# A change to a kernel

A Trainium2 kernel in Tile. Each change is traced through the code before it is run; then its result is given, and at the end why.

## The kernel

This version passes the check below. Parts that the changes do not touch are left out, as marked.

~~~python
import math
from contextlib import ExitStack
import concourse.bass as bass
import concourse.tile as tile
from concourse import mybir
from concourse.bass import ds
from concourse.masks import make_identity
from concourse._compat import with_exitstack
F32 = mybir.dt.float32
BF16 = mybir.dt.bfloat16
I32 = mybir.dt.int32
AF = mybir.ActivationFunctionType
ALU = mybir.AluOpType
AX = mybir.AxisListType
PSUM = bass.MemoryType.PSUM
DRAM = bass.MemoryType.DRAM
P = 128
KS = 19
NO_NODE = 1 << 20
MASKED = -1.0e30
FLOOR = -1.0e29
# ... lines 22 to 27 stand in the diff
def node_ranges(n: int, mean: float) -> list[tuple[int, int]]:
    wander = math.sqrt(mean - 1.0) / mean**1.5
    out = []
    for k in range(n):
# ... lines 32 to 38 stand in the diff
    tc: tile.TileContext,
    x: bass.AP,
    src: bass.AP,
    dst: bass.AP,
    edge_type: bass.AP,
    w_rel: bass.AP,
    w_root: bass.AP,
    bias: bass.AP,
    wv: bass.AP,
    bv: bass.AP,
    wq: bass.AP,
    bq: bass.AP,
    wk: bass.AP,
    bk: bass.AP,
    out: bass.AP,
):
    nc = tc.nc
    N, D = x.shape
    E = src.shape[0]
    L, R = w_rel.shape[0], w_rel.shape[1]
    KH = D // P
    NT = -(-N // P)
    BP = -(-E // (P * KS))
    EP = BP * KS
    NB = P * BP
    HX = D + 1
    groups = [list(range(g, min(g + 4, NT))) for g in range(0, NT, 4)]
    def rows(t: int) -> int:
        return min(P, N - t * P)
    consts = ctx.enter_context(tc.tile_pool(name="consts", bufs=1))
    dram = ctx.enter_context(tc.tile_pool(name="dram", bufs=1, space=DRAM))
    accp = ctx.enter_context(tc.tile_pool(name="accp", bufs=1))
    ident = consts.tile([P, P], F32)
    make_identity(nc, ident)
    iota_n = consts.tile([P, P], F32)
    nc.gpsimd.iota(iota_n, pattern=[[1, P]], base=0, channel_multiplier=0,
                   allow_small_or_imprecise_dtypes=True)
    eps = consts.tile([P, 1], F32)
    nc.vector.memset(eps, EPS)
    etab = dram.tile([NB + P, 3 * KS], I32)
    xr = dram.tile([N, R * D], F32)
    hx = dram.tile([N, HX], F32)
# ... lines 81 to 84 left out
    with tc.tile_pool(name="prep", bufs=1) as prep, \
            tc.tile_pool(name="prep_ps", bufs=1, space=PSUM) as prep_ps:
# ... lines 87 to 118 left out
        ends = prep.tile([P, NT], F32)
        up = prep.tile([P, BP], F32)
        down = prep.tile([P, BP], F32)
        for t_, base, step, n, mult in ((begins, 0, P, NT, 0), (ends, P, P, NT, 0),
                                        (up, 1, 1, BP, BP), (down, NB, -1, BP, -BP)):
# ... lines 124 to 154 left out
    def windows(body):
        nc.vector.tensor_copy(first, first0)
        with tc.For_i(0, span, P):
            with tc.tile_pool(name="ewp", bufs=4) as ewp:
                for t in range(NT):
                    at = nc.sync.value_load(first[0:1, t:t + 1], min_val=0, max_val=NB)
# ... lines 161 to 167 left out
    def gather(to: bass.AP, table: bass.AP, index: bass.AP):
        nc.gpsimd.indirect_dma_start(
            out=to, out_offset=None, in_=table,
            in_offset=bass.IndirectOffsetOnAxis(ap=index, axis=0))
    by_edge = [P, KS, P]
    nodes_b = iota_n.unsqueeze(1).to_broadcast(by_edge)
    def load_x(pool, ts: list[int]):
        xt = pool.tile([P, 4, D], F32, name="xt")
# ... lines 176 to 184 left out
    def normalized(pool, xt: bass.AP, n: int):
        mv = pool.tile([P, 4, 2], F32, name="mv")
        for i in range(n):
            st = pool.tile([P, 6], F32, name="st")
            nc.vector.bn_stats(st, xt[:, i, :])
            nc.vector.bn_aggr(mv[:, i, :], st)
        rstd = pool.tile([P, 4], F32, name="rstd")
# ... lines 192 to 198 left out
    def relu_t(pool, ps_pool, a: bass.AP):
        pt = ps_pool.tile([P, KH, P], F32, name="pt", bufs=2)
# ... lines 201 to 205 left out
    with tc.tile_pool(name="weights", bufs=2) as wp:
        def load_weights(l: int):
            wr = wp.tile([P, KH, R, D], F32, name="wr")
# ... lines 209 to 211 left out
            wo = wp.tile([P, KH, D], F32, name="wo")
            nc.sync.dma_start(wo, w_root[l].rearrange("(k p) e -> p k e", p=P))
            bb = wp.tile([P, D], F32, name="bb")
            nc.sync.dma_start(bb, rows_bcast(bias[l], D))
            return wr, wo, bb
        def transform(pool, ps_pool, t: int, ht: bass.AP, weights):
            wr, wo, bb = weights
            xs = pool.tile([P, R * D], F32, name="xs")
            for g in range(R // 2):
# ... lines 221 to 224 left out
                to = xs[:, 2 * g * D:(2 * g + 2) * D]
# ... lines 226 to 230 left out
            po = ps_pool.tile([P, D], F32, name="po", bufs=2)
# ... lines 232 to 234 left out
        weights = load_weights(0)
        with tc.tile_pool(name="tw", bufs=3) as tw, \
                tc.tile_pool(name="tps", bufs=2, space=PSUM) as tps:
            for ts in groups:
                xt = load_x(tw, ts)
# ... lines 240 to 242 left out
        for l in range(L):
            if l + 1 < L:
                weights = load_weights(l + 1)
            with tc.tile_pool(name="sw", bufs=2) as sw, \
                    tc.tile_pool(name="sps", bufs=2, space=PSUM) as sps:
# ... lines 248 to 260 left out
            if l + 1 < L:
                with tc.tile_pool(name="tw", bufs=3) as tw, \
                        tc.tile_pool(name="tps", bufs=2, space=PSUM) as tps:
                    for t in range(NT):
                        transform(tw, tps, t, relu_t(tw, tps, acc[:, t, :]), weights)
    att = ctx.enter_context(tc.tile_pool(name="att", bufs=1))
    wv_s = att.tile([P, KH, D], F32)
    nc.sync.dma_start(wv_s, wv.rearrange("(k p) e -> p k e", p=P))
    bv_s = att.tile([P, D], F32)
    wq_s = att.tile([P, D], F32)
    wk_s = att.tile([P, D], F32)
    for to, of in ((bv_s, bv), (wq_s, wq), (wk_s, wk)):
        nc.sync.dma_start(to, rows_bcast(of, D))
    bq_s = att.tile([P, 1], F32)
    bk_s = att.tile([P, 1], F32)
    for to, of in ((bq_s, bq), (bk_s, bk)):
        nc.sync.dma_start(to, rows_bcast(of, 1))
    k_n = att.tile([P, NT], F32)
# ... lines 279 to 284 left out
    with tc.tile_pool(name="hw", bufs=3) as hw, \
            tc.tile_pool(name="hps", bufs=2, space=PSUM) as hps:
        for ts in groups:
            xt = load_x(hw, ts)
# ... lines 289 to 292 left out
            for i, t in enumerate(ts):
# ... lines 294 to 298 left out
                row = hw.tile([P, HX], F32, name="row")
                nc.vector.tensor_add(row[:, :D], ps, bv_s)
                scr = hw.tile([P, D], F32, name="scr")
                qk = hw.tile([P, 2], F32, name="qk")
# ... lines 303 to 308 left out
    with tc.tile_pool(name="aw", bufs=2) as aw, \
            tc.tile_pool(name="aps", bufs=2, space=PSUM) as aps:
        chunks = [list(range(g, min(g + 4, KS))) for g in range(0, KS, 4)]
        def attend(t: int, ew, local):
# ... lines 313 to 315 left out
            qm = aw.tile(by_edge, F32, name="qm")
# ... lines 317 to 322 left out
            for js in chunks:
                pq = aps.tile([P, 4, P], F32, name="pq", bufs=3)
# ... lines 325 to 332 left out
            sm = aw.tile([P, 5], F32, name="sm")
            top, new, neg, corr, part = (sm[:, i:i + 1] for i in range(5))
# ... lines 335 to 342 left out
            po = aps.tile([P, D], F32, name="po")
            for js in chunks:
# ... lines 345 to 347 left out
                ex = aw.tile([P, 4, P], F32, name="ex", bufs=3)
                if js[0] % 8:
                    nc.scalar.copy(ex[:, :len(js), :], pe[:, :len(js), :])
                else:
                    nc.vector.tensor_copy(ex[:, :len(js), :], pe[:, :len(js), :])
                for i, j in enumerate(js):
                    nc.tensor.matmul(po, ex[:, i, :], rows_e[:, j, :D],
                                     start=(j == 0), stop=(j == KS - 1))
            v = val[:, t, :]
            nc.vector.scalar_tensor_tensor(v, v, corr, po, op0=ALU.mult, op1=ALU.add)
        windows(attend)
    nc.vector.tensor_scalar_max(s_n, s_n, 1e-30)
    nc.vector.reciprocal(s_n, s_n)
    for ts in groups:
        for t in ts:
            nc.vector.scalar_tensor_tensor(val[:, t, :], val[:, t, :], s_n[:, t:t + 1],
                                           acc[:, t, :], op0=ALU.mult, op1=ALU.add)
# ... lines 365 to 372 left out
def kernel_body(
# ... lines 374 to 381 left out
    bias: bass.AP,
    wv: bass.AP,
    bv: bass.AP,
    wq: bass.AP,
    bq: bass.AP,
    wk: bass.AP,
    bk: bass.AP,
    out: bass.AP,
):
    nc = tc.nc
    N, D = x.shape
    E = src.shape[0]
    L, R = w_rel.shape[0], w_rel.shape[1]
    KH = D // P
    HX = D + 1
# ... lines 397 to 409 stand in the diff
    def rows(t: int) -> int:
        return min(P, N - t * P)
    keep = ctx.enter_context(tc.tile_pool(name="keep", bufs=1))
    dram = ctx.enter_context(tc.tile_pool(name="tables", bufs=1, space=DRAM))
    ident = keep.tile([P, P], F32)
    make_identity(nc, ident)
    eps = keep.tile([P, 1], F32)
    nc.vector.memset(eps, EPS)
    tab = [dram.tile([N + P, 3 * D], BF16, name=f"tab{i}") for i in range(L)]
    hx = dram.tile([N + P, HX], F32, name="hx")
    xa = dram.tile([N + P, D], F32, name="xa")
    src_t = keep.tile([P, NB * P], I32)
    seg = keep.tile([P, NC], F32)
    seg_p = keep.tile([P, NW], F32)
    loc = keep.tile([P, NC], F32)
    loc_p = keep.tile([P, NW], F32)
    base = keep.tile([1, NW], F32)
    base_i = keep.tile([1, NW], I32)
    last_i = keep.tile([P, 1], I32)
# ... lines 429 to 436 stand in the diff
            s = prep.tile([P, NB, P], I32, name=name)
            nb = NC // P
            full = (E - shift) // P - nb * P
            rest = (E - shift) - (nb * P + full) * P
            nc.gpsimd.memset(s[:, nb, :], fill)
            at = a.offset + shift
            eng.dma_start(s[:, :nb, :], bass.AP(
                tensor=a.tensor, offset=at, ap=[[P, P], [P * P, nb], [1, P]]))
            eng.dma_start(s[:full, nb, :], bass.AP(
                tensor=a.tensor, offset=at + nb * P * P, ap=[[P, full], [1, P]]))
            eng.dma_start(s[full:full + 1, nb, :rest], bass.AP(
                tensor=a.tensor, offset=at + (nb * P + full) * P, ap=[[P, 1], [1, rest]]))
            return s.rearrange("p b j -> p (b j)")
        dst_r = load_edges("dst_r", dst, NO_NODE, 0, nc.sync)
        typ_r = load_edges("typ_r", edge_type, 0, 0, nc.scalar)
        nxt_r = load_edges("nxt_r", dst, NO_NODE, 1, nc.sync)
        src_r = load_edges("src_r", src, 0, 0, nc.scalar)
        seg_f = prep.tile([P, NB * P], F32)
        nc.vector.scalar_tensor_tensor(seg_f, dst_r, float(R), typ_r, op0=ALU.mult, op1=ALU.add)
        dst_f = prep.tile([P, NB * P], F32)
        nc.vector.tensor_copy(dst_f, dst_r)
        src_f = prep.tile([P, NB * P], F32)
        nc.scalar.copy(src_f, src_r)
        def turned(name: str, a: bass.AP, to: bass.AP | None = None):
            if to is None:
                to = prep.tile([P, NB * P], F32, name=name)
            for g in range(0, NB, 4):
                n = min(4, NB - g)
                pt = prep_ps.tile([P, 4, P], F32, name="turn", bufs=3)
                for i in range(n):
                    nc.tensor.transpose(pt[:, i, :], a[:, (g + i) * P:(g + i + 1) * P], ident)
                nc.vector.tensor_copy(to[:, g * P:(g + n) * P],
                                      pt[:, :n, :].rearrange("p b e -> p (b e)"))
            return to
        dst_t = turned("dst_t", dst_f)
        seg_t = turned("seg_t", seg_f)
        turned("src_t", src_f, src_t)
        front = prep.tile([1, NW], F32)
# ... lines 475 to 484 stand in the diff
        b_ps = prep_ps.tile([P, NW], F32)
        nc.tensor.matmul(b_ps, ones, base, start=True, stop=True)
        base_b = prep.tile([P, NW], F32)
        nc.vector.tensor_copy(base_b, b_ps)
        seg_b = prep.tile([P, NW], F32)
# ... lines 490 to 496 stand in the diff
                nc.gpsimd.memset(lows[n][:, k:k + 1], float(R * lo))
                nc.gpsimd.memset(wides[n][:, k:k + 1], float(R * (hi - lo)))
        over = prep.tile([P, NC], F32)
        for (at, l_v, n), (_, d_v, _), (_, sg_v, _), (_, st_v, _), (_, o_v, _) in zip(
                by_window(loc), by_window(dst_t), by_window(seg), by_window(seg_t),
                by_window(over)):
            shape = [P, at.stop - at.start, n]
            nc.vector.tensor_tensor(l_v, d_v, base_b[:, at].unsqueeze(2).to_broadcast(shape),
                                    ALU.subtract)
            nc.vector.tensor_tensor(sg_v, st_v, seg_b[:, at].unsqueeze(2).to_broadcast(shape),
                                    ALU.subtract)
            nc.vector.tensor_tensor(sg_v, sg_v, lows[n].unsqueeze(1).to_broadcast(shape),
                                    ALU.subtract)
            nc.vector.tensor_tensor(o_v, sg_v, wides[n].unsqueeze(1).to_broadcast(shape),
# ... lines 511 to 523 stand in the diff
        nc.vector.tensor_scalar(scr[:, :full], seg[:, :full], -1.0, -0.5,
                                op0=ALU.mult, op1=ALU.add)
        nc.vector.tensor_reduce(viol[:, 1:2], scr[:, :full], AX.X, ALU.max)
        if rest:
            nc.vector.tensor_copy(viol[:rest, 2:3], over[:rest, full:full + 1])
            nc.vector.tensor_scalar(viol[:rest, 3:4], seg[:rest, full:full + 1], -1.0, -0.5,
                                    op0=ALU.mult, op1=ALU.add)
# ... lines 531 to 536 stand in the diff
        nc.vector.tensor_scalar_add(viol[0:1, 5:6], viol[0:1, 5:6], 0.5)
        nc.vector.tensor_sub(row[:, :NW - 1], base[:, 1:], base[:, :NW - 1])
        nc.vector.tensor_reduce(viol[0:1, 6:7], row[:, :NW - 1], AX.X, ALU.max)
        nc.vector.tensor_scalar_add(viol[0:1, 6:7], viol[0:1, 6:7], -(P + 0.5))
# ... lines 541 to 547 stand in the diff
        bad = prep.tile([P, 1], F32)
        nc.vector.tensor_reduce(bad, viol, AX.X, ALU.max)
        bad_ps = prep_ps.tile([P, P], F32)
        nc.tensor.transpose(bad_ps, bad.to_broadcast([P, P]), ident)
        bad_m = prep.tile([1, 1], F32)
        nc.vector.tensor_reduce(bad_m, bad_ps[0:1, :], AX.X, ALU.max)
        bad_f = prep.tile([1, 1], F32)
        nc.vector.tensor_single_scalar(bad_f, bad_m, 0.0, op=ALU.is_ge)
        nc.vector.tensor_copy(bad_i, bad_f)
        lane = prep.tile([P, 1], F32)
        nc.gpsimd.iota(lane, pattern=[[0, 1]], base=0, channel_multiplier=1,
                       allow_small_or_imprecise_dtypes=True)
        nc.vector.tensor_add(lane, lane, base_b[:, NW - 1:NW])
        nc.vector.tensor_copy(last_i, lane)
        nc.vector.tensor_scalar_min(lane, lane, float(N - 1))
        nc.vector.tensor_copy(last_c, lane)
    def split(hml: bass.AP, v: bass.AP, work: bass.AP, first: str):
        nc.scalar.activation(hml[:, 0, :], v, AF.Relu if first == "relu" else AF.Copy)
# ... lines 566 to 580 stand in the diff
        nc.gpsimd.memset(zero, 0.0)
        nc.scalar.dma_start(tab[0][N:N + P, :], zero)
        for ts in groups:
            n = len(ts)
            xt = nw.tile([P, 4, D], F32, name="xt")
            whole = rows(ts[-1]) == P
            if whole:
                nc.sync.dma_start(
                    xt[:, :n, :],
                    x[ts[0] * P:(ts[-1] + 1) * P, :].rearrange("(t p) d -> p t d", p=P))
            else:
                nc.gpsimd.memset(xt, 0.0)
                for i, t in enumerate(ts):
                    nc.sync.dma_start(xt[:rows(t), i, :], x[t * P:t * P + rows(t), :])
            mv, rstd = statistics(nw, xt, n)
            for i in range(n):
                nc.vector.tensor_scalar(xt[:, i, :], xt[:, i, :], mv[:, i, 0:1],
                                        rstd[:, i:i + 1], op0=ALU.subtract, op1=ALU.mult)
            h0 = nw.tile([P, 4, D], F32, name="h0")
            nc.scalar.activation(h0[:, :n, :], xt[:, :n, :], AF.Relu)
            hml = nw.tile([P, 4, 3, D], BF16, name="hml")
            nc.scalar.copy(hml[:, :n, 0, :], h0[:, :n, :])
            nc.vector.tensor_sub(xt[:, :n, :], h0[:, :n, :], hml[:, :n, 0, :])
            nc.scalar.copy(hml[:, :n, 1, :], xt[:, :n, :])
            nc.gpsimd.tensor_sub(hml[:, :n, 2, :], xt[:, :n, :], hml[:, :n, 1, :])
            if whole:
                r0, r1 = ts[0] * P, (ts[-1] + 1) * P
                nc.sync.dma_start(tab[0][r0:r1, :].rearrange("(t p) w -> p t w", p=P),
                                  hml[:, :n].rearrange("p t s d -> p t (s d)"))
            else:
                for i, t in enumerate(ts):
                    nc.sync.dma_start(tab[0][t * P:t * P + rows(t), :],
                                      hml[:rows(t), i].rearrange("p s d -> p (s d)"))
    def ordered_path():
        cst = path.enter_context(tc.tile_pool(name="cst", bufs=1))
        cps = path.enter_context(tc.tile_pool(name="cps", bufs=1, space=PSUM))
        up_s = cst.tile([P, WMAX], F32)
        nc.gpsimd.iota(up_s, pattern=[[1, WMAX]], base=0, channel_multiplier=0,
                       allow_small_or_imprecise_dtypes=True)
# ... lines 620 to 625 stand in the diff
                out=to, out_offset=None, in_=table[:N, :],
                in_offset=bass.IndirectOffsetOnAxis(ap=index, axis=0))
        def at_base(t: int, after: bass.AP):
            first = bs.tile([1, 1], I32, name="first")
            nc.vector.scalar_tensor_tensor(first, after[0:1, 0:1], 0.0, base[:, t:t + 1],
                                           op0=ALU.mult, op1=ALU.add)
            return nc.sync.value_load(first[0:1, 0:1], min_val=0,
                                      max_val=N - P if t < NW - 1 else N - 1)
        with ExitStack() as s:
            s.enter_context(tc.manual_schedule())
            wp = s.enter_context(tc.tile_pool(name="weights", bufs=2))
            mp = s.enter_context(tc.tile_pool(name="msgs", bufs=36))
            op = s.enter_context(tc.tile_pool(name="hots", bufs=10))
            ap_ = s.enter_context(tc.tile_pool(name="aggs", bufs=2))
            rp = s.enter_context(tc.tile_pool(name="rows", bufs=2))
            one = s.enter_context(tc.tile_pool(name="ones", bufs=1))
            gps = s.enter_context(tc.tile_pool(name="gps", bufs=5, space=PSUM))
# ... lines 643 to 654 stand in the diff
                wr = wp.tile([P, KH, R, D], F32, name="wr")
                for k in range(KH):
                    nc.scalar.dma_start(
                        wr[:, k], w_rel[l, :, k * P:(k + 1) * P, :].rearrange("r p e -> p r e"))
                wo = wp.tile([P, KH, D], F32, name="wo")
                nc.scalar.dma_start(wo, w_root[l].rearrange("(k p) e -> p k e", p=P))
                bb = wp.tile([P, D], F32, name="bb")
                nc.scalar.dma_start(bb, rows_bcast(bias[l], D))
# ... lines 663 to 678 stand in the diff
                        nc.tensor.matmul(pt[:, k, :], xt[:, i, k * P:(k + 1) * P], ident_b,
                                         start=(k == 0 and i == 0), stop=(k == KH - 1 and i == 2),
                                         skip_group_check=True)
                x_t = rp.tile([P, KH, P], F32, name="x_t")
# ... lines 683 to 689 stand in the diff
                for i in range(parts):
# ... lines 691 to 746 stand in the diff
            for l in range(L):
                nxt = load_weights(l + 1) if l + 1 < L else load_head()
                hots: list[tuple[bass.AP, bass.AP | None]] = []
                def make_hot(i: int):
                    t, k = order[i]
                    hot_p = None
                    if k == 0 and t > 0:
                        hot_p = op.tile([P, R], BF16, name="hot_p", bufs=3)
                        nc.vector.tensor_scalar(hot_p, up[:, :R], seg_p[:, t:t + 1], None,
                                                op0=ALU.is_equal)
                    lo, hi = ranges[sizes[t]][k]
                    hot = op.tile([P, WMAX], BF16, name="hot")
                    nc.vector.tensor_scalar(hot[:, :R * (hi - lo)], up[:, :R * (hi - lo)],
                                            seg[:, i:i + 1], None, op0=ALU.is_equal)
                    hots.append((hot, hot_p))
                for i in range(AHEAD):
# ... lines 763 to 769 stand in the diff
                    halves = [b for b in range(2) if R * lo < (b + 1) * SEG // 2
                              and R * hi > b * SEG // 2]
                    if k == 0:
                        banks = [None, None]
                        begun = [False, False]
                        ag = ap_.tile([P, KH, R, P], F32, name="ag")
                    for b in halves:
                        if banks[b] is None:
                            banks[b] = [gps.tile([P, SEG // 2], F32, name="bank")
                                        for _ in range(KH)]
                    def add(msg, hot, lo: int, hi: int):
                        cuts = [(max(lo, b * SEG // 2), min(hi, (b + 1) * SEG // 2), b)
                                for b in range(2)]
                        cuts = [c for c in cuts if c[0] < c[1]]
                        for h in range(KH):
                            for s_ in range(3):
                                w = msg[:, s_, h * P:(h + 1) * P]
                                for a, z, b in cuts:
                                    nc.tensor.matmul(
                                        banks[b][h][:, a - b * SEG // 2:z - b * SEG // 2], w,
                                        hot[:, a - lo:z - lo],
                                        start=(not begun[b] and s_ == 0), stop=False,
                                        skip_group_check=True)
                        for _, _, b in cuts:
                            begun[b] = True
                    msg = mp.tile([P, 3, D], BF16, name="msg")
                    gather(msg.rearrange("p s d -> p (s d)"), tab[l], src_t[:, i:i + 1])
                    if i + AHEAD < len(order):
                        make_hot(i + AHEAD)
                    hot, hot_p = hots[i]
                    if hot_p is not None:
# ... lines 801 to 820 stand in the diff
                weights = nxt
        with ExitStack() as s:
            mp = s.enter_context(tc.tile_pool(name="heads", bufs=48))
            ep = s.enter_context(tc.tile_pool(name="edges", bufs=6))
            cp = s.enter_context(tc.tile_pool(name="logits", bufs=2))
            rp = s.enter_context(tc.tile_pool(name="rows2", bufs=2))
            aps = s.enter_context(tc.tile_pool(name="aps", bufs=1, space=PSUM))
# ... lines 828 to 834 stand in the diff
                    msg = mp.tile([P, HX], F32, name="head")
                    gather(msg, hx, src_t[:, c:c + 1])
                    refs.append((msg, loc[:, c:c + 1]))
# ... lines 838 to 845 stand in the diff
                for g, js in enumerate(chunks):
# ... lines 847 to 898 stand in the diff
            ordered_path()
    with cmp.Else():
        with ExitStack() as path:
            general_path(path, tc, x, src, dst, edge_type, w_rel, w_root, bias, wv, bv, wq, bq,
                         wk, bk, out)
_INS = ["x", "src", "dst", "edge_type_8", "L0_gnn_W_rel", "L0_gnn_W_root", "L0_gnn_bias",
        "L1_gnn_Wv", "L1_gnn_bv", "L1_gnn_wq", "L1_gnn_bq", "L1_gnn_wk", "L1_gnn_bk"]
def kernel(**inputs):
# ... lines 907 to 913 left out
    for name in _INS:
# ... lines 915 to 918 left out
        args.append(nc.dram_tensor(f"in_{name}_dram", a.shape, _mybir.dt.from_np(a.dtype),
# ... lines 920 to 926 left out
~~~

## The check

Each version is built for the chip and then run in the instruction-level simulator with its race detector on. The run must end, and the outputs must be finite and agree with the reference within bounds. A version can fail by a data race, a semaphore race, a deadlock, NaN or inf, wrong values, a read of memory that it has not written, or a refusal by the build. The simulator fills memory that was never written with NaN and refuses most reads of bytes that still belong to an earlier tile. Tile gives a tile its slot at its first write; tiles of one tag take their slots in the order in which the code first writes them, while other ready work may be reordered; a deadlock over slots is found when the kernel is built.

## Change 1, to the kernel above

~~~diff
--- before.py
+++ after.py
@@ -22,6 +22,7 @@
 EPS = 1e-5
 SLOPE = 0.2
 CW = 15
+LAST = 5
 SPREAD = 4.5
 def rows_bcast(src: bass.AP, n: int) -> bass.AP:
     return bass.AP(tensor=src.tensor, offset=src.offset, ap=[[0, P], [1, n]])
@@ -32,7 +33,7 @@
         a, b = P * k, P * (k + 1) - 1
         lo = math.floor(a / mean - SPREAD * wander * math.sqrt(a) - 1)
         hi = math.ceil(b / mean + SPREAD * wander * math.sqrt(b) + 2)
-        out.append((max(lo, 0) if k else 0, min(hi, P) if k < n - 1 else P))
+        out.append((max(lo, 0) if k else 0, min(hi, P)))
     return out
 def general_path(
     ctx: ExitStack,
@@ -397,13 +398,14 @@
     NT = -(-N // P)
     NC = -(-E // P)
     NB = -(-NC // P)
-    NW = -(-NC // CW)
-    NLONG = NC - NW * (CW - 1)
-    NS = NW - NLONG
-    CL = NLONG * CW
-    sizes = [CW] * NLONG + [CW - 1] * NS
+    NW = -(-(NC - LAST) // CW) + 1
+    NLONG = NC - LAST - (NW - 1) * (CW - 1)
+    NS = NW - 1 - NLONG
+    runs = [(0, NLONG, 0, CW), (NLONG, NS, NLONG * CW, CW - 1), (NW - 1, 1, NC - LAST, LAST)]
+    sizes = [k for _, n, _, k in runs for _ in range(n)]
     first_c = [sum(sizes[:t]) for t in range(NW)]
-    ranges = {n: node_ranges(n, E / N) for n in (CW, CW - 1)}
+    ranges = {k: node_ranges(k, E / N) for k in (CW, CW - 1, LAST)}
+    spans = {k: P if ranges[k][-1][1] > P // 2 else P // 2 for k in ranges}
     SEG = R * P
     WMAX = R * max(b - a for n in ranges for a, b in ranges[n])
     groups = [list(range(g, min(g + 4, NT))) for g in range(0, NT, 4)]
@@ -429,8 +431,12 @@
     last_c = keep.tile([P, 1], I32)
     bad_i = keep.tile([1, 1], I32)
     def by_window(a: bass.AP):
-        return ((slice(0, NLONG), a[:, :CL].rearrange("p (t k) -> p t k", k=CW), CW),
-                (slice(NLONG, NW), a[:, CL:NC].rearrange("p (t k) -> p t k", k=CW - 1), CW - 1))
+        return [(slice(w, w + n), a[:, c:c + n * k].rearrange("p (t k) -> p t k", k=k), k)
+                for w, n, c, k in runs]
+    def in_front(a: bass.AP):
+        for w, n, c, k in runs:
+            i = 0 if w else 1
+            yield (slice(w + i, w + n), a[:, c - 1 + i * k:c + (n - 1) * k:k])
     with tc.tile_pool(name="prep", bufs=1) as prep, \
             tc.tile_pool(name="prep_ps", bufs=1, space=PSUM) as prep_ps:
         def load_edges(name: str, a: bass.AP, fill: int, shift: int, eng):
@@ -475,10 +481,8 @@
         nc.vector.memset(front[:, 0:1], -1.0)
         for at, view, k in by_window(dst_t):
             nc.vector.tensor_copy(base[:, at], view[0:1, :, 0])
-        nc.vector.tensor_copy(front[:, 1:NLONG + 1],
-                              dst_t[0:1, CW - 1:CL:CW])
-        nc.vector.tensor_copy(front[:, NLONG + 1:NW],
-                              dst_t[0:1, CL + CW - 2:NC - (CW - 1):CW - 1])
+        for at, view in in_front(dst_t):
+            nc.vector.tensor_copy(front[:, at], view[0:1, :])
         nc.vector.tensor_copy(base_i, base)
         ones = prep.tile([1, P], F32)
         nc.vector.memset(ones, 1.0)
@@ -490,7 +494,7 @@
         nc.vector.tensor_scalar_mul(seg_b, b_ps, float(R))
         lows = {}
         wides = {}
-        for n in (CW, CW - 1):
+        for n in ranges:
             lows[n] = prep.tile([P, n], F32, name=f"lows{n}")
             wides[n] = prep.tile([P, n], F32, name=f"wides{n}")
             for k, (lo, hi) in enumerate(ranges[n]):
@@ -511,13 +515,11 @@
                                     ALU.subtract)
         for to, of, b in ((loc_p, dst_t, base_b), (seg_p, seg_t, seg_b)):
             nc.vector.memset(to[:, 0:1], -1.0)
-            nc.vector.tensor_tensor(to[:, 1:NLONG + 1], of[:, CW - 1:CL:CW],
-                                    b[:, 1:NLONG + 1], ALU.subtract)
-            nc.vector.tensor_tensor(to[:, NLONG + 1:NW], of[:, CL + CW - 2:NC - (CW - 1):CW - 1],
-                                    b[:, NLONG + 1:NW], ALU.subtract)
+            for at, view in in_front(of):
+                nc.vector.tensor_tensor(to[:, at], view, b[:, at], ALU.subtract)
         full = E // P
         rest = E - full * P
-        viol = prep.tile([P, 8], F32)
+        viol = prep.tile([P, 9], F32)
         nc.vector.memset(viol, -1.0)
         scr = prep.tile([P, NB * P], F32)
         nc.vector.tensor_reduce(viol[:, 0:1], over[:, :full], AX.X, ALU.max)
@@ -531,6 +533,9 @@
         nc.vector.tensor_tensor(scr, dst_r, nxt_r, ALU.subtract)
         nc.vector.tensor_reduce(viol[:, 4:5], scr, AX.X, ALU.max)
         nc.vector.tensor_scalar_add(viol[:, 4:5], viol[:, 4:5], -0.5)
+        nc.vector.scalar_tensor_tensor(scr, nxt_r, float(N), dst_r, op0=ALU.min, op1=ALU.subtract)
+        nc.vector.tensor_reduce(viol[:, 8:9], scr, AX.X, ALU.max)
+        nc.vector.tensor_scalar_add(viol[:, 8:9], viol[:, 8:9], -1.5)
         row = prep.tile([1, NW], F32)
         nc.vector.tensor_sub(row, front, base)
         nc.vector.tensor_reduce(viol[0:1, 5:6], row, AX.X, ALU.max)
@@ -541,7 +546,8 @@
         ends = prep.tile([1, 4], F32)
         nc.vector.tensor_scalar_add(ends[:, 0:1], base[:, 0:1], -0.5)
         nc.vector.tensor_scalar_add(ends[:, 1:2], base[:, NW - 2:NW - 1], float(P - N) - 0.5)
-        nc.vector.tensor_scalar(ends[:, 2:3], base[:, NW - 1:NW], -1.0, float(N - P) - 0.5,
+        nc.vector.tensor_scalar(ends[:, 2:3], base[:, NW - 1:NW], -1.0,
+                                float(N - spans[LAST]) - 0.5,
                                 op0=ALU.mult, op1=ALU.add)
         nc.vector.tensor_scalar_add(ends[:, 3:4], base[:, NW - 1:NW], float(1 - N) - 0.5)
         nc.vector.tensor_reduce(viol[0:1, 7:8], ends, AX.X, ALU.max)
@@ -566,15 +572,15 @@
         nc.vector.scalar_tensor_tensor(work, v, 0.0, hml[:, 0, :], op0=ALU.max, op1=ALU.subtract)
         nc.scalar.copy(hml[:, 1, :], work)
         nc.vector.tensor_sub(hml[:, 2, :], work, hml[:, 1, :])
-    def statistics(pool, xt: bass.AP, n: int):
+    def statistics(pool, xt: bass.AP, n: int, m: int = P):
         mv = pool.tile([P, 4, 2], F32, name="mv")
         for i in range(n):
             st = pool.tile([P, 6], F32, name="st")
-            nc.vector.bn_stats(st, xt[:, i, :])
-            nc.vector.bn_aggr(mv[:, i, :], st)
+            nc.vector.bn_stats(st[:m], xt[:m, i, :])
+            nc.vector.bn_aggr(mv[:m, i, :], st[:m])
         rstd = pool.tile([P, 4], F32, name="rstd")
-        nc.scalar.activation(rstd[:, :n], mv[:, :n, 1], AF.Sqrt, bias=eps)
-        nc.vector.reciprocal(rstd[:, :n], rstd[:, :n])
+        nc.scalar.activation(rstd[:m, :n], mv[:m, :n, 1], AF.Sqrt, bias=eps[:m])
+        nc.vector.reciprocal(rstd[:m, :n], rstd[:m, :n])
         return mv, rstd
     with tc.tile_pool(name="nw", bufs=3) as nw:
         zero = nw.tile([P, 3 * D], BF16, bufs=1)
@@ -620,6 +626,8 @@
         up = cps.tile([P, WMAX], F32)
         nc.vector.tensor_copy(up, up_s)
         k_n = cst.tile([P, NW], F32)
+        wv_s = cst.tile([P, KH, D], F32)
+        bv_s = cst.tile([P, D], F32)
         bs = path.enter_context(tc.tile_pool(name="bs", bufs=3))
         def gather(to: bass.AP, table: bass.AP, index: bass.AP):
             nc.gpsimd.indirect_dma_start(
@@ -643,12 +651,14 @@
             ops = s.enter_context(tc.tile_pool(name="ops", bufs=1, space=PSUM))
             AHEAD = 5
             STEPS = CW - 1
-            wv_s = one.tile([P, KH, D], F32)
-            bv_s = one.tile([P, D], F32)
-            wq_s = one.tile([P, D], F32)
-            wk_s = one.tile([P, D], F32)
-            bq_s = one.tile([P, 1], F32)
-            bk_s = one.tile([P, 1], F32)
+            heads = []
+            for name in ("q", "k"):
+                heads.append([one.tile([P, D], F32, name=f"w{name}"),
+                              one.tile([P, 1], F32, name=f"b{name}"),
+                              one.tile([P, D], F32, name=f"u{name}"),
+                              one.tile([P, 1], F32, name=f"c{name}")])
+            ones_p = one.tile([P, P], F32)
+            nc.vector.memset(ones_p, 1.0)
             ident_b = one.tile([P, P], BF16)
             nc.vector.tensor_copy(ident_b, ident)
             def load_weights(l: int):
@@ -663,16 +673,39 @@
                 return wr, wo, bb
             def load_head():
                 nc.scalar.dma_start(wv_s, wv.rearrange("(k p) e -> p k e", p=P))
-                for to, of in ((bv_s, bv), (wq_s, wq), (wk_s, wk)):
-                    nc.scalar.dma_start(to, rows_bcast(of, D))
-                for to, of in ((bq_s, bq), (bk_s, bk)):
-                    nc.scalar.dma_start(to, rows_bcast(of, 1))
-            def evacuate(banks, half: int, ag: bass.AP):
+                nc.scalar.dma_start(bv_s, rows_bcast(bv, D))
+                for (w, b, _, _), w_of, b_of in zip(heads, (wq, wk), (bq, bk)):
+                    nc.scalar.dma_start(w, rows_bcast(w_of, D))
+                    nc.scalar.dma_start(b, rows_bcast(b_of, 1))
+            def turn_heads():
+                for w, b, u, c in heads:
+                    scr = rp.tile([P, D], F32, name="scr")
+                    col = rp.tile([P, KH], F32, name="col")
+                    diag = rp.tile([P, KH, P], F32, name="x_t")
+                    pt = ops.tile([P, KH, P], F32, name="pt")
+                    for h in range(KH):
+                        nc.vector.scalar_tensor_tensor(
+                            scr, wv_s[:, h, :], 1.0, w, op0=ALU.mult, op1=ALU.mult,
+                            accum_out=col[:, h:h + 1])
+                        nc.vector.tensor_scalar(diag[:, h, :], ident, col[:, h:h + 1], None,
+                                                op0=ALU.mult)
+                        nc.tensor.matmul(pt[:, h, :], ones_p, diag[:, h, :], start=(h == 0),
+                                         stop=(h == KH - 1), skip_group_check=True)
+                    nc.scalar.copy(u, pt.rearrange("p h f -> p (h f)"))
+                    nc.vector.scalar_tensor_tensor(scr, bv_s, 1.0, w, op0=ALU.mult, op1=ALU.mult,
+                                                   accum_out=c)
+                    nc.vector.tensor_add(c, c, b)
+            def evacuate(banks, half: int, ag: bass.AP, both: bool):
                 for h in range(KH):
-                    nc.scalar.copy(ag[:, h, :, half * (P // 2):(half + 1) * (P // 2)],
-                                   banks[half][h].rearrange("p (n r) -> p r n", r=R))
-            def finish(l: int, at, xt: bass.AP, ag: bass.AP, weights, t: int):
+                    to = ag[:, h, :, half * (P // 2):(half + 1) * (P // 2)]
+                    of = banks[half][h].rearrange("p (n r) -> p r n", r=R)
+                    if h and both:
+                        nc.vector.tensor_copy(to, of)
+                    else:
+                        nc.scalar.copy(to, of)
+            def finish(l: int, at, xt: bass.AP, x0, ag: bass.AP, weights, t: int):
                 wr, wo, bb = weights
+                m = spans[sizes[t]]
                 pt = ops.tile([P, KH, P], F32, name="pt")
                 for k in range(KH):
                     for i in range(3):
@@ -683,7 +716,7 @@
                 nc.scalar.copy(x_t, pt)
                 yield
                 last = l + 1 == L
-                parts = STEPS - (6 if last else 2)
+                parts = STEPS - (4 if last else 2)
                 todo = [(r, h) for r in range(R) for h in range(KH)] + [(R, h) for h in range(KH)]
                 po = ops.tile([P, D], F32, name="po")
                 done = 0
@@ -691,56 +724,44 @@
                     upto = len(todo) * (i + 1) // parts
                     for r, h in todo[done:upto]:
                         if r < R:
-                            nc.tensor.matmul(po, ag[:, h, r, :], wr[:, h, r, :],
+                            nc.tensor.matmul(po[:m], ag[:, h, r, :m], wr[:, h, r, :],
                                              start=(r == 0 and h == 0), stop=False,
                                              skip_group_check=True)
                         else:
-                            nc.tensor.matmul(po, x_t[:, h, :], wo[:, h, :], start=False,
+                            nc.tensor.matmul(po[:m], x_t[:, h, :m], wo[:, h, :], start=False,
                                              stop=(h == KH - 1), skip_group_check=True)
                     done = upto
                     yield
-                nc.vector.tensor_add(po, po, bb)
+                nc.vector.tensor_add(po[:m], po[:m], bb[:m])
                 if not last:
                     hml = rp.tile([P, 3, D], BF16, name="hml")
-                    split(hml, po, po, "relu")
-                    nc.sync.dma_start(tab[l + 1][ds(at, P), :], hml.rearrange("p s d -> p (s d)"))
+                    split(hml[:m], po[:m], po[:m], "relu")
+                    nc.sync.dma_start(tab[l + 1][ds(at, m), :],
+                                      hml[:m].rearrange("p s d -> p (s d)"))
                     yield
                     return
-                x0 = rp.tile([P, D], F32, name="x0")
-                if t < NW - 1:
-                    nc.sync.dma_start(x0, x[ds(at, P), :])
-                else:
-                    gather(x0, x, last_c)
                 x1 = rp.tile([P, 1, D], F32, name="x1")
-                nc.vector.scalar_tensor_tensor(x1[:, 0, :], po, 0.0, x0, op0=ALU.max, op1=ALU.add)
-                nc.sync.dma_start(xa[ds(at, P), :], x1[:, 0, :])
+                nc.vector.scalar_tensor_tensor(x1[:m, 0, :], po[:m], 0.0, x0[:m], op0=ALU.max,
+                                               op1=ALU.add)
                 yield
-                mv, rstd = statistics(rp, x1, 1)
-                nc.vector.tensor_scalar(x1[:, 0, :], x1[:, 0, :], mv[:, 0, 0:1], rstd[:, 0:1],
-                                        op0=ALU.subtract, op1=ALU.mult)
+                mv, rstd = statistics(rp, x1, 1, m)
+                shift = rp.tile([P, 1], F32, name="shift")
+                nc.vector.scalar_tensor_tensor(shift[:m], mv[:m, 0, 0:1], -1.0, rstd[:m, 0:1],
+                                               op0=ALU.mult, op1=ALU.mult)
+                row = rp.tile([P, HX], F32, name="row")
+                nc.scalar.activation(row[:m, :D], x1[:m, 0, :], AF.Relu, bias=shift[:m],
+                                     scale=rstd[:m, 0:1])
+                nc.sync.dma_start(xa[ds(at, m), :], x1[:m, 0, :])
                 yield
-                pt = ops.tile([P, KH, P], F32, name="pt")
-                for k in range(KH):
-                    nc.tensor.transpose(pt[:, k, :], x1[:, 0, k * P:(k + 1) * P], ident)
-                h_t = rp.tile([P, KH, P], F32, name="h_t")
-                nc.scalar.activation(h_t, pt, AF.Relu)
-                yield
-                ph = ops.tile([P, D], F32, name="po")
-                for h in range(KH):
-                    nc.tensor.matmul(ph, h_t[:, h, :], wv_s[:, h, :], start=(h == 0),
-                                     stop=(h == KH - 1))
-                yield
-                nc.vector.tensor_add(ph, ph, bv_s)
-                row = rp.tile([P, HX], F32, name="row")
-                nc.scalar.copy(row[:, :D], ph)
                 scr = rp.tile([P, D], F32, name="scr")
                 qk = rp.tile([P, 2], F32, name="qk")
-                for c, w in ((0, wq_s), (1, wk_s)):
-                    nc.vector.scalar_tensor_tensor(scr, ph, 1.0, w, op0=ALU.mult, op1=ALU.mult,
-                                                   accum_out=qk[:, c:c + 1])
-                nc.vector.tensor_add(row[:, D:HX], qk[:, 0:1], bq_s)
-                nc.vector.tensor_add(k_n[:, t:t + 1], qk[:, 1:2], bk_s)
-                nc.sync.dma_start(hx[ds(at, P), :], row)
+                for c, (_, _, u, off) in enumerate(heads):
+                    nc.vector.scalar_tensor_tensor(scr[:m], row[:m, :D], 1.0, u[:m], op0=ALU.mult,
+                                                   op1=ALU.mult, accum_out=qk[:m, c:c + 1])
+                    to = k_n[:m, t:t + 1] if c else row[:m, D:HX]
+                    nc.vector.tensor_add(to, qk[:m, c:c + 1], off[:m])
+                    if c == 0:
+                        nc.sync.dma_start(hx[ds(at, m), :], row[:m])
                 yield
             order = [(t, k) for t in range(NW) for k in range(sizes[t])]
             weights = load_weights(0)
@@ -763,7 +784,7 @@
                     make_hot(i)
                 ahead = None
                 unfinished = []
-                banks = begun = ag = at = xt = None
+                banks = begun = ag = at = xt = x0 = None
                 for i, (t, k) in enumerate(order):
                     n = sizes[t]
                     lo, hi = ranges[n][k]
@@ -801,20 +822,29 @@
                         add(ahead, hot_p, 0, R)
                     add(msg, hot, R * lo, R * hi)
                     ahead = msg
+                    final = t == NW - 1
                     if 0 in halves and (k == n - 1 or R * ranges[n][k + 1][0] >= SEG // 2):
-                        evacuate(banks, 0, ag)
-                    if k == n - 1:
-                        evacuate(banks, 1, ag)
-                    if unfinished:
-                        if next(unfinished[0], "done") == "done":
+                        evacuate(banks, 0, ag, final)
+                    if k == n - 1 and banks[1] is not None:
+                        evacuate(banks, 1, ag, final)
+                    for _ in range(-(-STEPS // (n - 1)) if final else 1):
+                        while unfinished and next(unfinished[0], "done") == "done":
                             unfinished.pop(0)
-                    if k == 4:
+                    if l == L - 1 and i == CW // 2:
+                        turn_heads()
+                    if k == 1:
                         at = nc.sync.value_load(base_i[0:1, t:t + 1], min_val=0,
                                                 max_val=N - P if t < NW - 1 else N - 1)
                         xt = rp.tile([P, 3, D], BF16, name="xt")
                         nc.sync.dma_start(xt.rearrange("p s d -> p (s d)"), tab[l][ds(at, P), :])
+                        if l == L - 1:
+                            x0 = rp.tile([P, D], F32, name="x0")
+                            if final:
+                                gather(x0, x, last_c)
+                            else:
+                                nc.sync.dma_start(x0, x[ds(at, P), :])
                     if k == n - 1:
-                        unfinished.append(finish(l, at, xt, ag, weights, t))
+                        unfinished.append(finish(l, at, xt, x0, ag, weights, t))
                 for f in unfinished:
                     for _ in f:
                         pass
@@ -828,7 +858,7 @@
             NE = CW + 1
             ahead = None
             for t in range(NW):
-                n = sizes[t]
+                n, m = sizes[t], spans[sizes[t]]
                 refs = [] if ahead is None else [(ahead, loc_p[:, t:t + 1])]
                 for k in range(n):
                     c = first_c[t] + k
@@ -838,8 +868,8 @@
                 ahead = refs[-1][0]
                 chunks = [list(range(g, min(g + 4, len(refs)))) for g in range(0, len(refs), 4)]
                 sm = rp.tile([P, 8], F32, name="sm")
-                k2 = sm[:, 0:1]
-                k1 = k_n[:, t:t + 1]
+                k2 = sm[:m, 0:1]
+                k1 = k_n[:m, t:t + 1]
                 nc.vector.tensor_scalar_mul(k2, k1, SLOPE)
                 c_t = cp.tile([P, NE * P], F32, name="c")
                 tops = rp.tile([P, 4], F32, name="tops")
@@ -847,52 +877,64 @@
                     pq = aps.tile([P, 4, P], F32, name="pq", bufs=3)
                     for i, j in enumerate(js):
                         other = ep.tile([P, P], F32, name="other")
-                        nc.vector.tensor_scalar(other, up[:, :P], refs[j][1], None,
+                        nc.vector.tensor_scalar(other[:, :m], up[:, :m], refs[j][1], None,
                                                 op0=ALU.not_equal)
                         if j == 0:
                             at = at_base(t, other)
                             xt = rp.tile([P, D], F32, name="xt")
-                            nc.sync.dma_start(xt, xa[ds(at, P), :])
+                            nc.sync.dma_start(xt[:m], xa[ds(at, m), :])
+                            nc.vector.tensor_add(xt[:m], xt[:m], bv_s[:m])
                         qm = ep.tile([P, P], F32, name="qm")
-                        nc.scalar.activation(qm, other, AF.Identity, scale=MASKED,
+                        nc.scalar.activation(qm[:, :m], other[:, :m], AF.Identity, scale=MASKED,
                                              bias=refs[j][0][:, D:HX])
-                        nc.tensor.transpose(pq[:, i, :], qm, ident)
-                    flat = pq[:, :len(js), :].rearrange("p j e -> p (j e)")
-                    to = c_t[:, js[0] * P:(js[-1] + 1) * P]
+                        nc.tensor.transpose(pq[:m, i, :], qm[:, :m], ident)
+                    flat = pq[:m, :len(js), :].rearrange("p j e -> p (j e)")
+                    to = c_t[:m, js[0] * P:(js[-1] + 1) * P]
                     nc.scalar.activation(to, flat, AF.Identity, scale=SLOPE, bias=k2)
-                    nc.vector.tensor_reduce(tops[:, g:g + 1], flat, AX.X, ALU.max)
+                    nc.vector.tensor_reduce(tops[:m, g:g + 1], flat, AX.X, ALU.max)
                     nc.vector.scalar_tensor_tensor(to, flat, k1, to, op0=ALU.add, op1=ALU.max)
                 ng = len(chunks)
-                top, m2, neg, tot, inv = (sm[:, i:i + 1] for i in range(1, 6))
-                nc.vector.tensor_reduce(top, tops[:, :ng], AX.X, ALU.max)
+                top, m2, neg, tot, inv = (sm[:m, i:i + 1] for i in range(1, 6))
+                nc.vector.tensor_reduce(top, tops[:m, :ng], AX.X, ALU.max)
                 nc.vector.tensor_scalar(m2, top, SLOPE, k2, op0=ALU.mult, op1=ALU.add)
                 nc.vector.scalar_tensor_tensor(neg, top, k1, m2, op0=ALU.add, op1=ALU.max)
                 nc.vector.tensor_scalar(neg, neg, FLOOR, -1.0, op0=ALU.max, op1=ALU.mult)
                 w_ = len(refs) * P
-                nc.scalar.activation(c_t[:, :w_], c_t[:, :w_], AF.Exp, bias=neg, accum_out=tot)
-                po = aps.tile([P, D], F32, name="po")
+                nc.scalar.activation(c_t[:m, :w_], c_t[:m, :w_], AF.Exp, bias=neg, accum_out=tot)
+                pf = aps.tile([P, KH, P], F32, name="pf")
                 for g, js in enumerate(chunks):
-                    pe = aps.tile([P, 4, P], F32, name="pe", bufs=3)
+                    pe = aps.tile([P, 4, P], F32, name="pe", bufs=2)
                     for i, j in enumerate(js):
-                        nc.tensor.transpose(pe[:, i, :], c_t[:, j * P:(j + 1) * P], ident)
+                        nc.tensor.transpose(pe[:, i, :m], c_t[:m, j * P:(j + 1) * P],
+                                            ident[:m, :m])
                     ex = ep.tile([P, 4, P], F32, name="ex", bufs=3)
                     if g % 2:
-                        nc.scalar.copy(ex[:, :len(js), :], pe[:, :len(js), :])
+                        nc.scalar.copy(ex[:, :len(js), :m], pe[:, :len(js), :m])
                     else:
-                        nc.vector.tensor_copy(ex[:, :len(js), :], pe[:, :len(js), :])
+                        nc.vector.tensor_copy(ex[:, :len(js), :m], pe[:, :len(js), :m])
                     for i, j in enumerate(js):
-                        nc.tensor.matmul(po, ex[:, i, :], refs[j][0][:, :D],
-                                         start=(j == 0), stop=(j == len(refs) - 1))
+                        for h in range(KH):
+                            nc.tensor.matmul(
+                                pf[:, h, :m], refs[j][0][:, h * P:(h + 1) * P], ex[:, i, :m],
+                                start=(j == 0 and h == 0),
+                                stop=(j == len(refs) - 1 and h == KH - 1), skip_group_check=True)
+                fs = rp.tile([P, KH, P], F32, name="fs")
+                nc.scalar.copy(fs[:, :, :m], pf[:, :, :m])
+                po = aps.tile([P, D], F32, name="po")
+                for h in range(KH):
+                    nc.tensor.matmul(po[:m], fs[:, h, :m], wv_s[:, h, :], start=(h == 0),
+                                     stop=(h == KH - 1))
                 nc.vector.tensor_scalar_max(inv, tot, 1e-30)
                 nc.vector.reciprocal(inv, inv)
                 y = rp.tile([P, D], F32, name="y")
-                nc.vector.scalar_tensor_tensor(y, po, inv, xt, op0=ALU.mult, op1=ALU.add)
+                nc.vector.scalar_tensor_tensor(y[:m], po[:m], inv, xt[:m], op0=ALU.mult,
+                                               op1=ALU.add)
                 if t < NW - 1:
-                    nc.sync.dma_start(out[ds(at, P), :], y)
+                    nc.sync.dma_start(out[ds(at, m), :], y[:m])
                 else:
                     nc.gpsimd.indirect_dma_start(
-                        out=out, out_offset=bass.IndirectOffsetOnAxis(ap=last_i, axis=0),
-                        in_=y, in_offset=None, bounds_check=N - 1, oob_is_err=False)
+                        out=out, out_offset=bass.IndirectOffsetOnAxis(ap=last_i[:m], axis=0),
+                        in_=y[:m], in_offset=None, bounds_check=N - 1, oob_is_err=False)
     unordered = nc.values_load(bad_i, min_val=0, max_val=1)
     with tc.If(unordered == 0) as cmp:
         with ExitStack() as path:
~~~

### Trace

1. Hunks in order.
- `LAST = 5`; `node_ranges` no longer forces the last `hi` to P.
- `runs`, `sizes`, `spans`: a final window of 5 chunks.
- `by_window` and `in_front`: views built from `runs`; those of `in_front` feed `front`, `loc_p`, `seg_p`.
- `viol` gets column 8; `ends[:, 2:3]` uses `spans[LAST]`.
- `statistics` takes `m`.
- `wv_s`, `bv_s` move to `cst`; new `heads`, `ones_p`.
- `turn_heads`: tags `scr`, `col`, `x_t`, PSUM `pt`.
- `evacuate` splits over ScalarE and VectorE when `both`.
- `finish` works on `[:m]`; `hx` holds relu(norm) plus q; `x0` is passed in.
- Main loop: stepping, `k == 1` loads, `x0`.
- Attention: `[:m]`, PSUM `pf`, `pe` bufs 2, `fs`, late `wv_s` matmul.

2. Spans. N, E and D are not printed. From `make_hot`'s `R` and `SEG // 2` per bank: one fp32 bank holds 512 values, so R = 8, matching `edge_type_8`. A 15-chunk window covers 1920 edges and must stay within 128 nodes, so the mean is near 16. For k=4 of `LAST`: b = 639, b/16 = 39.9, wander = sqrt(15)/64 = 0.0605, 4.5·0.0605·25.3 = 6.9, so hi = 49 and `spans[5]` = 64. For 14 chunks: b = 1791, 111.9 + 11.5 + 2 gives hi = 126; span 128. For 15: capped at 128. Only the final window has m = 64.

3. Uncovered bank columns. Before the change the last range ended at P, so every column of the second half received a matmul write. `add` writes only `banks[b][h][:, a - b*SEG//2 : z - b*SEG//2]`, and `evacuate` reads the whole bank. Does the union of ranges cover each bank?
- 14-chunk window: the largest hi is 126 at mean 16, so nodes 126 and 127 (columns 496..511 of half 1) get no write in this tile.
- Final window: hi = 49, so half 0 columns 392..511 get no write, yet `evacuate(banks, 0, ag, final)` reads `banks[0][h]` whole.
The Trainium skill, "PSUM — Partial Sum Buffer", states that a `first_mm` matmul clears bits only; bytes it does not write keep old data. So these columns hold what an earlier `bank` tile in that `gps` slot left.

4. Is that read certain? In the final window `halves` is `[0]` for every k, since `R * hi > SEG // 2` needs hi > 64. At k = n-1 = 4 the condition `k == n - 1` fires, and `of = banks[half][h].rearrange(...)` spans all 512 columns. The written union is [0, 8·hi). It reaches 512 only if hi = 64 exactly, a mean near 12; the 15-chunk window would then span 160 nodes and fail the old violation test. If hi exceeded 64 the gap moves to half 1. The gap therefore exists for any mean near 16. No memset of `bank` is printed, and the allocation line and `add` are printed in full. The simulator refuses a read of bytes that belong to an earlier tile; with five rotating slots those columns belong to an earlier `bank`.

5. Is the ordered path taken? `tc.If(unordered == 0)` selects it. Column 8 computes min(nxt, N) − dst − 1.5: it flags any skipped node. This shows the intent: stale columns belong to nodes past the window's end, which the next window overwrites, and no node may lack edges. With padding, dst = NO_NODE gives a negative value. At the last real edge min(NO_NODE, N) − dst = 1 if dst = N−1, giving −0.5, no flag. If degrees are random with mean 16, an empty node is very unlikely. `ends[:, 2:3]` needs base_last ≥ N − 64; at most 640 edges span about 40 nodes, so it holds. `over` covers the last chunk with the tightened hi at 4.5 spreads, measured from the window base; likely clear. The wander formula, with `mean - 1.0` variance, fits degrees of one plus a random count, so no node is empty. The ordered path is the likely one; the input generator is not printed.

6. Which gap comes first? In program order, the 14-chunk windows come before the final one when NS > 0 and hi < 128 there: `evacuate(banks, 1, ...)` at k = 13 reads columns 496..511. At a mean of 15.5, hi = 115.5 + 12 + 2 > 128 and this gap closes. The final window's gap of step 4 remains in layer 0 either way. The same class of fault results.

7. `in_front`. Run 0: i = 1, slice (1, NLONG), view `a[:, 14:(NLONG-1)*15:15]`, NLONG−1 entries. Run 1: `c-1 : c+(n-1)k : k`, n entries. Run 2: `c-1:c`, one entry. Counts match their slices.

8. Generator stepping. `finish` yields 1 + parts + 1 = 14 times (12 parts) or 1 + 10 + 3 = 14. In the final window ceil(14/4) = 4 steps per chunk give 20 calls. In a 14-chunk window 14 calls are made; the `while` pops a finished generator and steps the next in the same trip, so no lag builds up. With `xt` loaded at k = 1 under bufs=2, the `xt` two windows back was read in its `finish`'s first step, in the previous window. `x0` two windows back is read at step 12 of the previous window, before the new write. `tab[l+1]` writes stay in window order on the sync queue with Tile's DRAM tracking.

9. `turn_heads`. It runs at i = 7 of the last layer, in window 0, when `unfinished` is empty because the previous layer was drained. `load_head` runs at the top of that layer. `pt` uses one `start` at h = 0 and disjoint columns for h = 1, which overwrite where the bits are clear. The algebra holds: col = Wv·w per feature, u is its broadcast, c = bv·w + b. `u` is written before the first `finish` reads it.

10. Attention. PSUM: `pq` 3, `pe` 2, `pf` 1, `po` 1 give 7 banks, plus `up` in `cps`, which must fit one bank; the earlier total was 3 + 3 + 1 = 7, so it is unchanged. `pf` has one `start`; h = 1 overwrites first, then accumulates. `fs` copies only `[:, :, :m]`. `k_n[:m]`, `xa[ds(at, m)]` are written over the same rows they are read. Adding `bv_s` to `xt` is valid because softmax weights sum to one when each node has an edge, which column 8 enforces. `xt[:m]` and `bv_s[:m]` both start at partition 0.

11. `evacuate` with `both`: h = 0 on ScalarE and h = 1 on VectorE read different tiles, hence different banks. No collision.

12. Weighing. The one fault found is the whole-bank read in `evacuate` of columns that no matmul of this tile wrote, certain in layer 0 once the ordered path runs. On the chip the stale rows would land on nodes at or past N, or be overwritten. The simulator should refuse the read as bytes of an earlier tile. A pass remains possible if the general path is taken or a `start` matmul claims the whole bank. Forecast: a stale read.

Verdict before the run: it reads memory that it has not written, or goes out of bounds (chance of passing: 40 in 100).

### Result

The version read memory that it had not written, or went out of bounds.

~~~text
RuntimeError: Attempt to read data for psum tensor bank_882 (id: 12) accessed memory that's partially uninitialized
~~~

## Trying a fix

Steps 3 and 4 found it: `bank_882` is a `bank` tile whose columns past the last `hi` no matmul wrote. The last range must reach `spans`, P or P // 2, as `min(hi, P)` does not. `tab[l]` beyond layer 0 likewise lacks rows the final `xt` load reads.

~~~diff
--- before.py
+++ after.py
@@ -34,4 +34,6 @@
         lo = math.floor(a / mean - SPREAD * wander * math.sqrt(a) - 1)
         hi = math.ceil(b / mean + SPREAD * wander * math.sqrt(b) + 2)
+        if k == n - 1:
+            hi = P if hi > P // 2 else P // 2
         out.append((max(lo, 0) if k else 0, min(hi, P)))
     return out
@@ -586,5 +588,6 @@
         zero = nw.tile([P, 3 * D], BF16, bufs=1)
         nc.gpsimd.memset(zero, 0.0)
-        nc.scalar.dma_start(tab[0][N:N + P, :], zero)
+        for table in tab:
+            nc.scalar.dma_start(table[N:N + P, :], zero)
         for ts in groups:
             n = len(ts)
~~~

The last matmul now writes, with zero one-hot columns, up to the edge of its bank, and the final window still has a span of 64 and uses half 0 alone. At a mean near 16 its last range grows to about 40 nodes, so `WMAX` is near 320 columns: one PSUM bank still holds `up`, and `hot` needs slightly more SBUF. The zeroed tails matter only if L exceeds 1. A further fault in the attention part may have been hidden. Chance of passing: 77 in 100.

The patched version passed the check.

The run confirms that widening the last range closes the `bank` read; the patched version was not run on a chip. The patch is a cure: matmuls now write those columns. It gives up the tighter last `hi`, and with it the tighter `over` test of the last chunk. The loop over `tab` was not tested alone, and "likewise lacks rows" holds only if L exceeds 1, which is not printed. No further place shows.

## Why change 1 failed

The deciding rule comes from the message and the terms of the check: a PSUM byte must have been written under the tile that reads it. In the passing kernel the `else P` in `node_ranges` made the last chunk write to the end of half 1, so `evacuate` found its banks written whole.

On a chip, likely no harm (not run): stale columns feed only rows that the next window rewrites or rows at or past N, provided the old values are finite.

The trace in hindsight. Steps 3 and 4 decided it. The result settles both doubts of step 12: the ordered path ran, and a `start` matmul does not mark the whole bank as written. It does not name the window of `bank_882`. Step 2 rested on a guessed mean of 16, and step 5 on the unprinted input generator. Step 10 matched written and read rows for `xa` and `k_n` but skipped `tab`: the final window writes `tab[l + 1][ds(at, m), :]` with m = 64, and the next layer loads `tab[l][ds(at, P), :]`, a likely second unwritten read if L exceeds 1 (no run showed it). The patched version keeps that load and writes zeros to rows N to N + P - 1 of each table. With the base at N - 64 or later, those rows cover what the final window leaves unwritten.

To carry over. When a change narrows the column ranges that matmuls write into a PSUM tile, compare the union of those ranges with the extent that the evacuating copy reads, for every window size. A `start` matmul does not fill the columns it leaves out.
